# A change to a kernel

A Trainium2 kernel in raw Bass. Each change is traced through the code before it is run; then its result is given, and at the end why.

## The inputs

From the reference program:

~~~python
kernel_name = 'mk_xattn_seq_d1_seqx_r8_1af5b7'
_drawn_inputs = setup_inputs
def setup_inputs(seed: int=0):
    np.random.seed(seed)
    _w = jnp.asarray
    def _rec_inputs():
        import jax
        import jax.numpy as jnp
        _rk = jax.random.key(seed)
        x = -0.0002928 + 1 * jax.random.normal(jax.random.fold_in(_rk, 1), (16, 100, 128), jnp.float32)
        _lenS = 100 - jax.random.randint(jax.random.fold_in(_rk, 7), (16,), 0, max(1, 100 // 4) + 1, jnp.int32)
        _lenS2 = 1444 - jax.random.randint(jax.random.fold_in(_rk, 8), (16,), 0, max(1, 1444 // 4) + 1, jnp.int32)
        _ctx_1024P = jax.random.normal(jax.random.fold_in(_rk, 11), (16, 16, 128), jnp.float32)
        _ctx_1024c = jax.random.dirichlet(jax.random.fold_in(_rk, 511), 0.3 * jnp.ones((16,), jnp.float32), (16, 1444))
        _ctx_1024t = jnp.einsum('bsk,bkd->bsd', _ctx_1024c, _ctx_1024P)
        _ctx_1024t = _ctx_1024t * jax.lax.rsqrt(jnp.mean(jnp.square(_ctx_1024t)) + 1e-12) * 0.953939
        ctx_1024 = -1.39393e-06 + 0.999914 * (_ctx_1024t + 0.3 * jax.random.normal(jax.random.fold_in(_rk, 611), (16, 1444, 128), jnp.float32))
        return (x, ctx_1024)
    x, ctx_1024 = _rec_inputs()
    def _L0_xattn_setup():
        import jax, jax.numpy as jnp
        import numpy as np
        NUM_HEADS = 16
        NEG = jnp.float32(-2 ** 32 + 1)
        key = jax.random.key(seed)
        ks = jax.random.split(key, 6)
        B, S, D = (2, 256, 128)
        init = (2.0 / (D + D)) ** 0.5
        return {'queries': jax.random.normal(ks[0], (B, S, D), jnp.float32), 'keys': jax.random.normal(ks[1], (B, S, D), jnp.float32), 'values': jax.random.normal(ks[2], (B, S, D), jnp.float32), 'Wq': jax.random.normal(ks[3], (D, D), jnp.float32) * init, 'bq': jnp.zeros((D,), jnp.float32), 'Wk': jax.random.normal(ks[4], (D, D), jnp.float32) * init, 'bk': jnp.zeros((D,), jnp.float32), 'Wv': jax.random.normal(ks[5], (D, D), jnp.float32) * init, 'bv': jnp.zeros((D,), jnp.float32)}
    _L0_xattn_all = _L0_xattn_setup()
    _L0_xattn_in = {k: v for k, v in _L0_xattn_all.items() if k in ('Wq', 'bq', 'Wk', 'bk', 'Wv', 'bv')}
    del _L0_xattn_all
    return {'x': x, 'ctx_1024': ctx_1024, 'L0_xattn_Wq': _L0_xattn_in['Wq'], 'L0_xattn_bq': _L0_xattn_in['bq'], 'L0_xattn_Wk': _L0_xattn_in['Wk'], 'L0_xattn_bk': _L0_xattn_in['bk'], 'L0_xattn_Wv': _L0_xattn_in['Wv'], 'L0_xattn_bv': _L0_xattn_in['bv']}
def setup_inputs(seed=0):
    import zlib
    import numpy as np
    out = dict(_drawn_inputs(seed))
    spreads = {'L0_xattn_bq': (0.0, 0.8), 'L0_xattn_bk': (0.0, 2.0), 'L0_xattn_bv': (0.0, 0.1)}
    factors = {}
    for name, (base, spread) in spreads.items():
        noise = np.random.default_rng([zlib.crc32(name.encode()), seed]).standard_normal(out[name].shape)
        drawn = base * np.exp(spread * noise) if base else spread * noise
        out[name] = jnp.asarray(drawn.astype(out[name].dtype))
    for name, factor in factors.items():
        out[name] = (out[name] * factor).astype(out[name].dtype)
    return out
~~~

## The kernel

This version passes the check below. Parts that the changes do not touch are left out, as marked.

~~~python
from contextlib import ExitStack
import concourse.bass as bass
from concourse import mybir
F32 = mybir.dt.float32
F32R = mybir.dt.float32r
I32 = mybir.dt.int32
ALU = mybir.AluOpType
ACT = mybir.ActivationFunctionType
AX = mybir.AxisListType
P = 128
BANK = 512
SLOTS = 4
HEADS = 16
QUAD = 4
PAIR = 2
VCOLS = 32
TILE = 64
SCORE_SLOTS = 3
# ... lines 19 to 36 left out
):
    B, SQ, D = x.shape
    SK = ctxT.shape[2]
    DH = D // HEADS
    SCALE = 1.0 / DH ** 0.5
    KT = -(-SK // P)
    SKP = KT * P
    QUADS = HEADS // QUAD
    PAIRS = HEADS // PAIR
    HALVES = 2
    HALF_PAIRS = PAIRS // HALVES
    HALF_QUADS = QUADS // HALVES
# ... lines 49 to 51 left out
    TCOLS = TILE_HEADS * SQ
    QCOLS = QUAD * SQ
    PCOLS = PAIR * SQ
    VW = D + 1
    VGROUP = 3
    VGROUPS = KT // VGROUP
    KCHUNKS = SKP // BANK
    KPARTS = 4
    KCOLS = SK // KPARTS
    assert KPARTS * KCOLS == SK and KCHUNKS <= KPARTS
    QB = 4
    QGROUPS = B // QB
# ... lines 64 to 67 left out
    SPANS = 4
    SPAN = SQ // SPANS
# ... lines 70 to 75 left out
    V_BANKS = (0, 1, 2, 3)
    Q_SPREAD_BANK = 4
# ... lines 78 to 82 left out
    with ctx:
        def sb(name, shape, dt=F32):
            return ctx.enter_context(nc.sbuf_tensor(name, shape, dt))
        def sem(name):
            return ctx.enter_context(nc.semaphore(name))
        wq_sb = sb("wq_sb", [P, D])
        wk_sb = sb("wk_sb", [P, D])
        wq_mixed = sb("wq_mixed", [P, D])
        wk_mixed = sb("wk_mixed", [P, D])
        wv_sb = sb("wv_sb", [P, VW])
        bq_sb = sb("bq_sb", [P, 1])
        bk_sb = sb("bk_sb", [P, 1])
# ... lines 95 to 101 left out
        queryT = sb("queryT", [P, B * SQ])
        query_rep = sb("query_rep", [P, QUADS, B * SQ], F32R)
        query_bd = sb("query_bd", [P, 2, QUADS, TCOLS], F32R)
        k_raw = sb("k_raw", [P, SKP])
        k_cent = sb("k_cent", [P, SKP])
        k_high = sb("k_high", [P, SK], F32R)
# ... lines 108 to 114 stand in the diff
        probs = sb("probs", [P, PROB_SLOTS, HALF_QUADS, QCOLS])
        turned = sb("turned", [P, HALVES, PAIR, SPANS, VCOLS])
        inv_den = sb("inv_den", [P, HALVES, PAIR, SPANS])
# ... lines 118 to 125 stand in the diff
        ones = sb("ones", [P, P])
        bound_terms = sb("bound_terms", [P, B])
# ... lines 128 to 132 left out
        g_values = values[:, 0].rearrange("p a b c -> p (a b c)")[:, 0:KT * D].rearrange("p (n w) -> p n w", w=D)
        g_mask = probs[:].rearrange("p a b c -> p (a b c)")[:, 0:SKP]
        g_scores = probs[:].rearrange("p a b c -> p (a b c)")[0:SQ, SKP:2 * SKP]
        g_probsT = values[:, 1].rearrange("p a b c -> p (a b c)")[:, 0:KT * P].rearrange("p (n q) -> p n q", q=P)
# ... lines 137 to 145 stand in the diff
        work_ps = psum[:, SCORE_SLOTS * HALF_QUADS + 1, :]
        o_spans = o_ps.rearrange("p (h j g r) -> p h j g r", h=HALVES, j=PAIR, g=SPANS)
        first_xT_loaded = sem("first_xT_loaded")
        xT_loaded = sem("xT_loaded")
        wq_loaded = sem("wq_loaded")
        bq_loaded = sem("bq_loaded")
# ... lines 152 to 158 stand in the diff
        ones_ready = sem("ones_ready")
        table_loaded = sem("table_loaded")
        wq_permuted = sem("wq_permuted")
        wk_permuted = sem("wk_permuted")
        values_zeroed = sem("values_zeroed")
        ident_ready = sem("ident_ready")
# ... lines 165 to 171 stand in the diff
        first_q_selected = sem("first_q_selected")
        first_q_spread = sem("first_q_spread")
# ... lines 174 to 183 stand in the diff
        work_filled = sem("work_filled")
        work_free = sem("work_free")
        k_max_ready = sem("k_max_ready")
        first_k_low = sem("first_k_low")
        k_high_ready = sem("k_high_ready")
        k_cent_ready = sem("k_cent_ready")
        k_low_ready = sem("k_low_ready")
        k_replicated = sem("k_replicated")
# ... lines 192 to 204 left out
        bound_made = sem("bound_made")
        kept_counted = sem("kept_counted")
        selectors_zeroed = sem("selectors_zeroed")
        selectors_ready = sem("selectors_ready")
# ... lines 209 to 214 stand in the diff
        g_prepared = sem("g_prepared")
        g_keys_made = sem("g_keys_made")
# ... lines 217 to 222 left out
        g_copied = sem("g_copied")
        g_summed = sem("g_summed")
# ... lines 225 to 231 stand in the diff
                return 0
            skipped = KPARTS if isinstance(b, int) and b == B - 1 else 0
            return FIRST_WORKS + WORKS * (b - 1) - skipped
        def pairs_loop(eng, first, last, body):
# ... lines 236 to 238 left out
        def general_path(eng, body, after=lambda: None):
            eng.wait_ge(path_chosen, 1)
            passed = eng.value_load(bounded[0:1, 0:1], min_val=0, max_val=B)
            with eng.If(passed < B):
                with nc.Fori(0, B, engines=[eng.engine]) as b:
                    body(b)
# ... lines 245 to 252 stand in the diff
            def load_keys(b, parity):
                sp.dma_start(keyT[:, parity, 0:SK], row(ctxT, b)).then_inc(key_loaded[parity], 16)
            def replicate(parity, source, slots):
                for s in slots:
                    sp.dma_start(k_parts[s:P:SLOTS, parity, :, 0:SK].bitcast(F32),
                                 source[:].bitcast(F32)).then_inc(k_replicated, 16)
            def spread_keys(b, parity):
                sp.wait_ge(k_high_ready, b + 1)
                replicate(parity, k_high, (0, 2))
                sp.wait_ge(k_low_ready, 2 * b + 1)
# ... lines 263 to 265 left out
            def load_residual(b, parity):
                for c in range(HALF_PAIRS):
                    at = c * VCOLS
                    sp.dma_start(residual[at:at + SPAN, parity], by_spans(x, b, c)
                                 ).then_inc(residual_loaded[parity], 16)
            def store(b, parity):
                sp.wait_ge(out_ready, b + 1)
# ... lines 273 to 286 stand in the diff
                sp.dma_start(keyT[:, 0, c * BANK:end], ctxT[0][:, c * BANK:end]
                             ).then_inc(first_keys_loaded[c], 16)
# ... lines 289 to 313 stand in the diff
                    sp.wait_ge(work_filled, works_before(b) + VGROUPS)
                    load_keys(b + 3, 1 - parity)
                sp.wait_ge(out_stored, 16 * HALF_PAIRS * b)
                load_residual(b + 1, 1 - parity)
                if spread:
                    sp.wait_ge(scores_ready, UNITS * (b + 1))
                    spread_keys(b + 2, parity)
            pairs_loop(sp, 1, B - 3, batch)
            batch(B - 3, (B - 3) % 2, load=False)
            batch(B - 2, (B - 2) % 2, load=False, spread=False)
            store(B - 2, B % 2)
# ... lines 325 to 330 stand in the diff
            general_path(sp, general, lambda: sp.wait_ge(g_stored, 16 * B))
        @block.gpsimd
        def _(pool):
            nc.gpsimd.memset(quad_base[:], 1.0).then_inc(base_step, 1)
            pool.wait_ge(base_step, 1)
            nc.gpsimd.affine_select(out=quad_base[:], in_=quad_base[:], compare_op=ALU.is_equal, fill=0.0, base=0,
                                    pattern=[[-1, QUADS], [-QUADS, 32]], channel_multiplier=1).then_inc(base_step, 1)
# ... lines 338 to 343 left out
            nc.gpsimd.memset(keyT[:, :, SK:SKP], 0.0).then_inc(pads_zeroed, 1)
            nc.gpsimd.memset(wv_sb[:, D:VW], 1.0).then_inc(pads_zeroed, 1)
            nc.gpsimd.memset(ident[:], 0.0).then_inc(ident_ready, 1)
            pool.wait_ge(ident_ready, 1)
            nc.gpsimd.affine_select(out=ident[:], in_=ident[:], compare_op=ALU.not_equal, fill=1.0, base=0,
                                    pattern=[[-1, P]], channel_multiplier=1).then_inc(ident_ready, 1)
# ... lines 350 to 374 stand in the diff
            nc.scalar.activation(unused[:], ones[:, 0:1], ACT.Exp).then_inc(table_loaded, 1)
            act.wait_ge(bq_loaded, 16)
# ... lines 377 to 385 left out
            def spread_first(c, quads):
                end = min((c + 1) * BANK, SK)
                for t in quads:
                    act.wait_ge(first_k_selected, c * QUADS + t + 1)
# ... lines 390 to 414 left out
        def _(pe):
            def work(index):
                if not isinstance(index, int) or index > 0:
                    pe.wait_ge(work_free, index)
            def project_keys(bank, parity, at, to):
                for m in range(0, P, VCOLS):
                    mm = nc.tensor.matmul(bank[m:m + VCOLS, 0:to - at], wk_mixed[:, m:m + VCOLS],
                                          keyT[:, parity, at:to], start=True, stop=True)
                return mm
            def project_values(bank, parity, g, n):
                at = (g * VGROUP + n) * P
                for m in range(0, P, VCOLS):
                    mm = nc.tensor.matmul(bank[m:m + VCOLS, n * VW:(n + 1) * VW],
                                          keyT[:, parity, at + m:at + m + VCOLS], wv_sb[:], start=True, stop=True)
                return mm
            def prepare(b, parity, k, index):
                if k == 0:
                    pe.wait_ge(key_loaded[parity], 8 * (b - parity) + 16 * parity)
                work(index)
                if k < KPARTS:
                    mm = project_keys(work_ps, parity, k * KCOLS, (k + 1) * KCOLS)
                else:
# ... lines 437 to 442 stand in the diff
                    if u == 0:
                        pe.wait_ge(first_k_spread, QUADS)
                        pe.wait_ge(first_q_spread, TILE_HEADS)
                elif u == 0:
                    pe.wait_ge(k_replicated, 16 * SLOTS * b)
# ... lines 448 to 450 left out
                for n in range(HALF_QUADS):
                    t = half * HALF_QUADS + n
                    for j in range(TILES):
                        rows = slice(j * TILE, (j + 1) * TILE)
                        mm = nc.tensor.matmul(scores_ps[:, u % SCORE_SLOTS, j, n * TCOLS:(n + 1) * TCOLS],
                                              k_parts[rows, parity, t, kt * P:(kt + 1) * P],
                                              query_bd[rows, parity, t, :], start=True, stop=True)
                mm.then_inc(scores_ready, 1)
            def value_products(b, parity, u):
# ... lines 460 to 465 left out
                for c in range(HALF_PAIRS):
                    n, tile = divmod(c, TILES)
                    mm = nc.tensor.matmul(
                        o_spans[c * VCOLS:(c + 1) * VCOLS, half, :, :, 0:SPAN],
                        values[:, parity, kt, half * HALF_PAIRS + c, :],
                        probs[:, u % PROB_SLOTS, tile, n * PCOLS:(n + 1) * PCOLS].rearrange(
                            "p (j g r) -> p j g r", j=PAIR, r=SPAN),
# ... lines 473 to 483 stand in the diff
                used = works_before(b)
                side = FIRST_SIDE_WORK if first else LAST_SIDE_WORK if last else SIDE_WORK
                def next_scores(u):
                    if u < UNITS:
                        scores(b, parity, u)
                    elif not last:
                        scores(b + 1, 1 - parity, u - UNITS)
# ... lines 491 to 497 stand in the diff
                    units = range(cycle * CYCLE, (cycle + 1) * CYCLE)
                    for step in side[cycle][:-1]:
                        side_work(step)
                    for u in units:
                        next_scores(u + LEAD)
                    if first and cycle == 0:
                        pe.wait_ge(first_k_spread, KCHUNKS * QUADS)
                    for step in side[cycle][-1:]:
                        side_work(step)
                    if last and cycle == CYCLES // 2:
                        check_batches(used)
                    if last and cycle == CYCLES // 2 + 1:
# ... lines 510 to 512 left out
                return used
# ... lines 514 to 520 stand in the diff
                                 start=True, stop=True).then_inc(checks_summed, 1)
            def count_batches():
                pe.wait_ge(check_step, 4)
                nc.tensor.matmul(work_ps[0:1, 0:1], batch_checks[:, 3:4], ones[0:B, 0:1],
                                 start=True, stop=True).then_inc(checks_summed, 1)
            def project_queries(g):
                nc.tensor.matmul(psum[:, Q_BANKS[g], 0:QB * SQ], wq_mixed[:], xT_sb[:, g * QB * SQ:(g + 1) * QB * SQ],
                                 start=True, stop=True).then_inc(q_projected, 1)
            def first_scores(u):
                if u < EARLY_UNITS:
                    pe.wait_ge(first_evacuated, KCHUNKS + (u + 1) * HALF_QUADS)
                scores(0, 0, u)
            def select(bank, t, high, low, high_kind, low_kind):
                nc.tensor.matmul(bank, selectors[:, t, high_kind], high, start=True, stop=False)
                return nc.tensor.matmul(bank, selectors[:, t, low_kind], low, start=False, stop=True)
# ... lines 536 to 538 left out
            pe.wait_ge(wq_permuted, 1)
            pe.wait_ge(first_xT_loaded, 16)
            project_queries(0)
            pe.wait_ge(wk_permuted, 1)
            for c in range(KCHUNKS):
                pe.wait_ge(first_keys_loaded[c], 16)
                project_keys(psum[:, K_BANKS[c], :], 0, c * BANK, min((c + 1) * BANK, SK)).then_inc(first_projected, 1)
# ... lines 546 to 552 stand in the diff
            for g in range(1, QGROUPS):
                project_queries(g)
            def first_values(g):
                if g > 0:
                    pe.wait_ge(first_evacuated, g)
                for n in range(VGROUP):
                    mm = project_values(psum[:, V_BANKS[g], :], 0, g, n)
                mm.then_inc(first_projected, 1)
# ... lines 561 to 595 left out
            used = batch(B - 1, 1, last=True)
            def general(b):
# ... lines 598 to 608 left out
                with nc.Fori(0, HEADS, engines=[pe.engine]) as h:
# ... lines 610 to 612 left out
                    for c in range(KCHUNKS):
                        mm = nc.tensor.matmul(psum[0:SQ, c, :], g_query, g_keys[:, c * BANK:(c + 1) * BANK],
# ... lines 615 to 617 left out
                    for kt in range(KT):
                        c, m = divmod(kt, BANK // P)
                        mm = nc.tensor.transpose(psum[:, KCHUNKS + c, m * P:m * P + SQ],
# ... lines 621 to 623 left out
                    for kt in range(KT):
                        mm = nc.tensor.matmul(work_ps[0:SQ, 0:DH], g_probsT[:, kt, 0:SQ],
                                              g_values[:, kt, bass.ds(h * DH, DH)],
                                              start=(kt == 0), stop=(kt == KT - 1))
                    mm.then_inc(g_summed, 1)
            general_path(pe, general)
        @block.vector
        def _(dve):
            v = nc.vector
            def read_keys(b, c, index, before=True):
                step = KCOLS if before else BANK
                at, to = c * step, min((c + 1) * step, SK)
                filled, free, bank = (work_filled, work_free, work_ps) if before else \
                    (first_projected, first_evacuated, psum[:, K_BANKS[c], :])
                if c == 0 and before:
                    dve.wait_ge(k_high_ready, b)
                    dve.wait_ge(k_cent_ready, b)
# ... lines 641 to 664 stand in the diff
                dve.wait_ge(filled, index + 1)
                work = bank[:, 0:VGROUP * VW].rearrange("p (n w) -> p n w", w=VW)
                v.tensor_scalar(keep[:, g * VGROUP:(g + 1) * VGROUP], work[:, :, D], 0.0, None, ALU.not_equal
                                ).then_inc(keep_ready, 1)
                v.tensor_tensor(v_biased[:, g], work[:, :, 0:D],
                                bv_sb[:].unsqueeze(1).to_broadcast([P, VGROUP, D]), ALU.add
                                ).then_inc(free, 1)
            def mask_values(b, parity, g, index, before=True):
                dve.wait_ge(keep_ready, VGROUPS * b + g + 1)
                dve.wait_ge(work_free if before else first_evacuated, index + 1)
                for n in range(VGROUP):
                    kt = g * VGROUP + n
                    v.tensor_scalar(values[:, parity, kt, :, 0:PAIR * DH],
                                    v_biased[:, g, n].rearrange("p (a w) -> p a w", w=PAIR * DH),
                                    0.0, keep[:, kt:kt + 1], ALU.max, ALU.mult).then_inc(v_ready, 1)
            def finish_values(b, parity, g, index):
                read_values(b, g, index)
                mask_values(b, parity, g, index)
            def finish_keep(b, parity):
                v.tensor_copy(values[:, parity, :, :, PAIR * DH],
                              keep[:].unsqueeze(2).to_broadcast([P, KT, PAIRS])).then_inc(v_ready, 1)
                at = slice(b, b + 1) if isinstance(b, int) else bass.ds(b, 1)
# ... lines 687 to 696 left out
            def turn_outputs(b):
                dve.wait_ge(pv_done, UNITS * (b + 1))
                v.transpose(turned[:].rearrange("p h j g w -> p (h j g w)"), o_ps).then_inc(o_copied, 1)
            def finish_outputs(b, parity):
                at = slice(b, b + 1) if isinstance(b, int) else bass.ds(b, 1)
                dve.wait_ge(o_copied, b + 1)
                v.tensor_scalar(inv_den[:], turned[:, :, :, :, PAIR * DH], DEN_FLOOR, None, ALU.max).then_inc(den_read, 1)
# ... lines 704 to 707 left out
                v.tensor_tensor(i, i, row_mask[:, :, at].rearrange("p g a -> p (g a)").unsqueeze(1).to_broadcast(
                    [P, HALVES * PAIR, SPANS]), ALU.mult).then_inc(den_masked, 1)
                dve.wait_ge(den_masked, b + 1)
                for j in range(PAIR):
                    v.tensor_tensor(o_norm[:, :, :, j * DH:(j + 1) * DH], turned[:, :, j, :, j * DH:(j + 1) * DH],
                                    inv_den[:, :, j].unsqueeze(3).to_broadcast([P, HALVES, SPANS, DH]),
                                    ALU.mult).then_inc(o_half_normed, 1)
# ... lines 715 to 730 stand in the diff
                    dve.wait_ge(k_cent_ready, b + 1)
                    low_keys(k_low_ready, slice(0, SK // 2))
# ... lines 733 to 765 stand in the diff
                    finish_outputs(b - 1, 1 - parity)
                    return
                for g in range(VGROUPS):
                    finish_values(b + 1, 1 - parity, g, used + g)
                    if g < 2:
                        finish_keys(b + 1, g)
                    elif g == 2:
# ... lines 773 to 805 stand in the diff
                                selectors[:, :, Q_HIGH, :, 0].bitcast(F32).rearrange("p t (j d) -> p t j d", d=DH),
                                AX.X, ALU.add).then_inc(selectors_ready, 1)
            def mix_columns(target, source, done):
                v.tensor_copy(target[:].rearrange("d (i t) -> d i t", t=QUADS),
                              source[:].rearrange("d (t i) -> d i t", t=QUADS)).then_inc(done, 1)
            v.memset(ones[:], 1.0).then_inc(ones_ready, 1)
# ... lines 812 to 833 stand in the diff
            dve.wait_ge(k_cent_ready, 1)
            dve.wait_ge(wv_loaded, 32)
            low_keys(first_k_low, slice(0, BANK))
            read_values(0, 0, KCHUNKS, False)
            read_values(0, 1, KCHUNKS + 1, False)
            low_keys(first_k_low, slice(BANK, 2 * BANK))
            read_values(0, 2, KCHUNKS + 2, False)
            read_values(0, 3, KCHUNKS + 3, False)
            low_keys(k_low_ready, slice(2 * BANK, SK))
            dve.wait_ge(values_zeroed, 1)
# ... lines 844 to 854 stand in the diff
            batch(B - 2, (B - 2) % 2, keys=False)
            batch(B - 1, 1, last=True)
            dve.wait_ge(checks_summed, 1)
            v.tensor_reduce(batch_checks[:, 0:1], work_ps[0:B, 0:HEADS], AX.X, ALU.max).then_inc(check_step, 1)
# ... lines 859 to 867 left out
            v.tensor_copy(bounded[:], work_ps[0:1, 0:1]).then_inc(path_chosen, 1)
# ... lines 869 to 872 left out
            def general(b):
                at = bass.ds(b, 1)
# ... lines 875 to 890 left out
                with nc.Fori(0, HEADS, engines=[dve.engine]) as h:
# ... lines 892 to 900 left out
                    v.tensor_tensor(g_scores, g_scores, g_mask[0:SQ], ALU.add).then_inc(g_masked, 1)
                    dve.wait_ge(g_masked, 4 * n + 2)
                    v.tensor_reduce(g_stat[:, 0:1], g_scores[:, 0:SK], AX.X, ALU.max).then_inc(g_masked, 1)
                    dve.wait_ge(g_masked, 4 * n + 3)
                    v.memset(g_scores[:, SK:SKP], 0.0)
                    v.tensor_scalar(g_stat[:, 1:2], g_stat[:, 0:1], -1.0, None, ALU.mult).then_inc(g_masked, 1)
# ... lines 907 to 909 left out
                    for c in range(KCHUNKS):
                        m = BANK // P
                        ins = v.tensor_copy(g_probsT[:, c * m:(c + 1) * m, 0:SQ],
                                            psum[:, KCHUNKS + c, :].rearrange("p (n q) -> p n q", q=P)[:, :, 0:SQ])
                    ins.then_inc(g_copied, 1)
                    dve.wait_ge(g_summed, n + 1)
                    dve.wait_ge(g_inverted, n + 1)
# ... lines 917 to 924 stand in the diff
def kernel(**inputs):
# ... lines 926 to 947 left out
~~~

## The check

Each version is built for the chip and then run in the instruction-level simulator with its race detector on. The run must end, and the outputs must be finite and agree with the reference within bounds. A version can fail by a data race, a semaphore race, a deadlock, NaN or inf, wrong values, a read of memory that it has not written, or a refusal by the build. The simulator fills memory that was never written with NaN and refuses most reads of bytes that still belong to an earlier tile.

## Change 1, to the kernel above

~~~diff
--- before.py
+++ after.py
@@ -108,7 +108,9 @@
         k_low = sb("k_low", [P, SK], F32R)
         k_parts = sb("k_parts", [P, 2, QUADS, SKP], F32R)
         k_chunk_max = sb("k_chunk_max", [P, KPARTS])
-        k_max = sb("k_max", [P, 2])
+        k_max = sb("k_max", [P, B])
+        late_high = sb("late_high", [P, QGROUPS - 1, QB * SQ], F32R)
+        late_low = sb("late_low", [P, QGROUPS - 1, QB * SQ], F32R)
         v_biased = sb("v_biased", [P, VGROUPS, VGROUP, D])
         keep = sb("keep", [P, KT])
         values = sb("values", [P, 2, KT, PAIRS, VCOLS])
@@ -118,8 +120,7 @@
         o_norm = sb("o_norm", [P, HALVES, SPANS, PAIR * DH])
         residual = sb("residual", [P, 2, HALVES, SPANS, PAIR * DH])
         row_mask = sb("row_mask", [P, SPANS, B])
-        x_sb = sb("x_sb", [SQ, B, D])
-        q_sum = sb("q_sum", [SQ, B])
+        row_pick = turned[0:SQ].rearrange("q h j g w -> q (h j) (g w)")
         q_mask = sb("q_mask", [SQ, B])
         q_max = sb("q_max", [P, B])
         head_sum = sb("head_sum", [P, HEADS])
@@ -137,9 +138,10 @@
         g_query = turned[:].rearrange("p h j g w -> p (h j g w)")[:, 0:SQ]
         g_out = o_norm[0:SQ].rearrange("q h g e -> q (h g e)")
         g_stat = sb("g_stat", [SQ, 4])
+        g_x = v_biased[0:SQ, 0, 0, :]
         xT_sb = values[:, 1].rearrange("p a b c -> p (a b c)")[:, 0:B * SQ]
-        q_high = k_parts[:, 1, 0:QGROUPS, 0:QB * SQ]
-        q_low = k_parts[:, 1, 0:QGROUPS, QB * SQ:2 * QB * SQ]
+        q_high = k_parts[:, 1, 0, 0:QB * SQ]
+        q_low = k_parts[:, 1, 1, 0:QB * SQ]
         psum = ctx.enter_context(nc.psum_tensor("psum", [P, SCORE_SLOTS * HALF_QUADS + 2, BANK], F32))
         scores_ps = psum[:, 0:SCORE_SLOTS * HALF_QUADS, :].rearrange("p (a b) c -> p a b c", b=HALF_QUADS)
         o_ps = psum[:, SCORE_SLOTS * HALF_QUADS, :]
@@ -152,7 +154,6 @@
         bk_loaded = sem("bk_loaded")
         wk_loaded = sem("wk_loaded")
         wv_loaded = sem("wv_loaded")
-        x_loaded = sem("x_loaded")
         first_keys_loaded = [sem(f"first_keys_loaded{c}") for c in range(KCHUNKS)]
         key_loaded = [sem("even_keys_loaded"), sem("odd_keys_loaded")]
         pads_zeroed = sem("pads_zeroed")
@@ -165,7 +166,6 @@
         mask_step = sem("mask_step")
         q_projected = sem("q_projected")
         q_relued = sem("q_relued")
-        q_high_ready = sem("q_high_ready")
         q_split = sem("q_split")
         base_step = sem("base_step")
         selectors_made = sem("selectors_made")
@@ -174,10 +174,11 @@
         first_k_selected = sem("first_k_selected")
         first_k_spread = sem("first_k_spread")
         q_replicated = sem("q_replicated")
-        q_summed = sem("q_summed")
-        q_masked = sem("q_masked")
+        rows_picked = sem("rows_picked")
+        late_high_ready = sem("late_high_ready")
+        late_split = sem("late_split")
+        late_replicated = sem("late_replicated")
         q_maxed = sem("q_maxed")
-        rows_masked = sem("rows_masked")
         residual_loaded = [sem("even_residual_loaded"), sem("odd_residual_loaded")]
         first_projected = sem("first_projected")
         first_evacuated = sem("first_evacuated")
@@ -209,6 +210,7 @@
         checks_summed = sem("checks_summed")
         check_step = sem("check_step")
         path_chosen = sem("path_chosen")
+        g_x_loaded = sem("g_x_loaded")
         g_loaded = sem("g_loaded")
         g_projected = sem("g_projected")
         g_values_projected = sem("g_values_projected")
@@ -225,7 +227,8 @@
         g_head_done = sem("g_head_done")
         g_out_made = sem("g_out_made")
         g_stored = sem("g_stored")
-        FIRST_WORKS = KPARTS + VGROUPS + KPARTS
+        SUMS = 1
+        FIRST_WORKS = SUMS + KPARTS + VGROUPS + KPARTS + 1
         WORKS = VGROUPS + KPARTS
         def works_before(b):
             if isinstance(b, int) and b == 0:
@@ -245,8 +248,6 @@
                 after()
         def row(ap, b):
             return ap[b] if isinstance(b, int) else ap[bass.ds(b, 1)].rearrange("a p n -> (a p) n")
-        def x_rows(b):
-            return x_sb[:, b, :] if isinstance(b, int) else x_sb[:, bass.ds(b, 1), :].rearrange("q a d -> q (a d)")
         block = ctx.enter_context(nc.Block())
         @block.sync
         def _(sp):
@@ -273,14 +274,6 @@
                 for c in range(HALF_PAIRS):
                     at = c * VCOLS
                     sp.dma_start(by_spans(out, b, c), residual[at:at + SPAN, parity]).then_inc(out_stored, 16)
-            def spread_masks():
-                sp.wait_ge(q_masked, 1)
-                sp.wait_ge(pads_zeroed, 4)
-                for c in range(HALF_PAIRS):
-                    for g in range(SPANS):
-                        at = c * VCOLS
-                        sp.dma_start(row_mask[at:at + SPAN, g, :], q_mask[g * SPAN:(g + 1) * SPAN, :]
-                                     ).then_inc(rows_masked, 16)
             sp.dma_start(wk_sb[:], Wk).then_inc(wk_loaded, 16)
             for c in range(KCHUNKS):
                 end = min((c + 1) * BANK, SK)
@@ -289,25 +282,29 @@
             sp.dma_start(wv_sb[:, 0:D], Wv).then_inc(wv_loaded, 16)
             sp.dma_start(bv_sb[:], bv.to_broadcast([P, D])).then_inc(wv_loaded, 16)
             load_keys(1, 1)
-            sp.dma_start(x_sb[:], x.rearrange("b q d -> q b d")).then_inc(x_loaded, 16)
-            sp.wait_ge(q_relued, 2)
-            for ready, count, source, slots in ((q_high_ready, 1, q_high, (0, 1)), (q_split, 3, q_low, (2, 3))):
+            sp.wait_ge(pads_zeroed, 4)
+            sp.wait_ge(first_evacuated, KCHUNKS)
+            load_residual(0, 0)
+            load_residual(1, 1)
+            for ready, count, source, slots in ((q_relued, 2, q_high, (0, 1)), (q_split, 2, q_low, (2, 3))):
                 sp.wait_ge(ready, count)
                 for n in slots:
-                    sp.dma_start(query_rep[n:P:SLOTS].rearrange("p t (g n) -> p t g n", n=QB * SQ).bitcast(F32),
+                    sp.dma_start(query_rep[n:P:SLOTS, :, 0:QB * SQ].bitcast(F32),
                                  source.bitcast(F32)).then_inc(q_replicated, 16)
             sp.wait_ge(first_evacuated, KCHUNKS + VGROUPS)
             load_keys(2, 0)
             sp.wait_ge(first_q_selected, 1)
             sp.wait_ge(q_replicated, 16 * SLOTS)
             spread_keys(1, 1)
-            spread_masks()
-            load_residual(0, 0)
-            load_residual(1, 1)
-            sp.wait_ge(work_filled, KPARTS + VGROUPS)
+            sp.wait_ge(work_filled, SUMS + KPARTS + VGROUPS)
             load_keys(3, 1)
             sp.wait_ge(scores_ready, UNITS)
             spread_keys(2, 0)
+            for ready, source, slots in ((late_high_ready, late_high, (0, 1)), (late_split, late_low, (2, 3))):
+                sp.wait_ge(ready, 1)
+                for n in slots:
+                    sp.dma_start(query_rep[n:P:SLOTS, :, QB * SQ:].bitcast(F32),
+                                 source[:].rearrange("p g n -> p (g n)").bitcast(F32)).then_inc(late_replicated, 16)
             def batch(b, parity, load=True, spread=True):
                 store(b - 1, 1 - parity)
                 if load:
@@ -325,6 +322,7 @@
             store(B - 1, 1 - B % 2)
             sp.wait_ge(out_stored, 16 * HALF_PAIRS * B)
             def general(b):
+                sp.dma_start(g_x, row(x, b)).then_inc(g_x_loaded, 16)
                 sp.dma_start(keyT[:, 0, 0:SK], row(ctxT, b)).then_inc(g_loaded, 16)
                 sp.wait_ge(g_out_made, b + 1)
                 sp.dma_start(row(out, b), g_out).then_inc(g_stored, 16)
@@ -350,25 +348,29 @@
             pool.wait_ge(ident_ready, 2)
             nc.gpsimd.memset(values[:, 0, :, :, PAIR * DH + 1:], 0.0).then_inc(values_zeroed, 1)
             nc.gpsimd.memset(k_parts[:, :, :, SK:SKP].bitcast(F32), 0.0).then_inc(pads_zeroed, 1)
-            nc.gpsimd.memset(residual[:], 0.0)
-            nc.gpsimd.memset(row_mask[:], 0.0).then_inc(pads_zeroed, 1)
+            nc.gpsimd.memset(residual[:], 0.0).then_inc(pads_zeroed, 1)
+            nc.gpsimd.memset(row_pick, 1.0).then_inc(rows_picked, 1)
+            pool.wait_ge(rows_picked, 1)
+            nc.gpsimd.affine_select(out=row_pick, in_=row_pick, compare_op=ALU.is_equal, fill=0.0, base=0,
+                                    pattern=[[-SPAN, SPANS], [0, HALF_PAIRS], [-1, VCOLS]], channel_multiplier=1
+                                    ).then_inc(rows_picked, 1)
             pool.wait_ge(first_evacuated, KCHUNKS + VGROUPS)
-            pool.wait_ge(q_projected, QGROUPS)
+            pool.wait_ge(work_filled, SUMS)
             nc.gpsimd.memset(values[:, 1, :, :, PAIR * DH + 1:], 0.0).then_inc(values_zeroed, 1)
         @block.scalar
         def _(act):
-            act.dma_start(wq_sb[:], Wq).then_inc(wq_loaded, 16)
+            act.dma_start(bk_sb[:], bk.rearrange("(t i) o -> i t o", t=QUADS), allow_slow_non_contiguous=True
+                          ).then_inc(bk_loaded, 16)
             act.dma_start(xT_sb[:, 0:QB * SQ].rearrange("p (b q) -> p b q", b=QB), xT[:, 0:QB, :]
                           ).then_inc(first_xT_loaded, 16)
+            act.dma_start(wq_sb[:], Wq).then_inc(wq_loaded, 16)
             act.dma_start(bq_sb[:], bq.rearrange("(t i) o -> i t o", t=QUADS), allow_slow_non_contiguous=True
                           ).then_inc(bq_loaded, 16)
-            act.dma_start(bk_sb[:], bk.rearrange("(t i) o -> i t o", t=QUADS), allow_slow_non_contiguous=True
-                          ).then_inc(bk_loaded, 16)
             act.dma_start(xT_sb[:, QB * SQ:].rearrange("p (b q) -> p b q", q=SQ), xT[:, QB:, :]
                           ).then_inc(xT_loaded, 16)
             def relu_queries(g):
                 act.wait_ge(q_projected, g + 1)
-                for target in (queryT[:, g * QB * SQ:(g + 1) * QB * SQ], q_high[:, g, :])[0:2 if g == 0 else 1]:
+                for target in (queryT[:, g * QB * SQ:(g + 1) * QB * SQ], q_high)[0:2 if g == 0 else 1]:
                     nc.scalar.activation(target, psum[:, Q_BANKS[g], 0:QB * SQ], ACT.Relu, bias=bq_sb[:]
                                          ).then_inc(q_relued, 1)
             act.wait_ge(ones_ready, 1)
@@ -437,6 +439,19 @@
                     for n in range(VGROUP):
                         mm = project_values(work_ps, parity, k - KPARTS, n)
                 mm.then_inc(work_filled, 1)
+            def sum_queries(index):
+                work(index)
+                for b in range(B):
+                    mm = nc.tensor.matmul(work_ps[0:SQ, b:b + 1], xT_sb[:, b * SQ:(b + 1) * SQ], ones[:, 0:1],
+                                          start=True, stop=True)
+                mm.then_inc(work_filled, 1)
+            def pick_rows(index):
+                work(index)
+                pe.wait_ge(rows_picked, 2)
+                for g in range(SPANS):
+                    mm = nc.tensor.matmul(work_ps[:, g * B:(g + 1) * B], row_pick[:, g, :], q_mask[:],
+                                          start=True, stop=True)
+                mm.then_inc(work_filled, 1)
             def scores(b, parity, u):
                 kt, half = divmod(u, HALVES)
                 if isinstance(b, int) and b == 0:
@@ -473,11 +488,12 @@
                         start=(u == 0), stop=(kt == KT - 1), skip_group_check=True)
                 mm.then_inc(pv_done, 1)
             NEXT, AFTER = 1, 2
+            SUM, ROWS = -1, -2
             KEYS = tuple((c, AFTER) for c in range(KPARTS))
             VALUES = tuple((KPARTS + g, NEXT) for g in range(VGROUPS))
             SIDE_WORK = tuple((step,) for step in VALUES + KEYS)
-            FIRST_SIDE_WORK = (((0, NEXT),), ((1, NEXT), (2, NEXT)), ((3, NEXT), VALUES[0]), VALUES[1:2], VALUES[2:3],
-                               (VALUES[3], KEYS[0]), KEYS[1:3], KEYS[3:4])
+            FIRST_SIDE_WORK = (((SUM, NEXT), (0, NEXT)), ((1, NEXT), (2, NEXT)), ((3, NEXT), VALUES[0]), VALUES[1:2],
+                               VALUES[2:3], (VALUES[3], KEYS[0]), KEYS[1:3], (KEYS[3], (ROWS, NEXT)))
             LAST_SIDE_WORK = ((),) * CYCLES
             assert CYCLES == len(SIDE_WORK) == len(FIRST_SIDE_WORK) == len(LAST_SIDE_WORK)
             def batch(b, parity, first=False, last=False, keys=True):
@@ -491,7 +507,13 @@
                 def side_work(step):
                     nonlocal used
                     k, ahead = step
-                    if keys or ahead == NEXT:
+                    if k == SUM:
+                        sum_queries(used)
+                        used = used + 1
+                    elif k == ROWS:
+                        pick_rows(used)
+                        used = used + 1
+                    elif keys or ahead == NEXT:
                         prepare(b + ahead, (parity + ahead) % 2, k, used)
                         used = used + 1
                 for cycle in range(CYCLES):
@@ -514,7 +536,7 @@
             def check_batches(used):
                 pe.wait_ge(selectors_ready, 1)
                 work(used)
-                pe.wait_ge(bound_made, B)
+                pe.wait_ge(bound_made, 1)
                 nc.tensor.matmul(work_ps[0:B, 0:HEADS], bound_terms[:], head_sum[:], start=True, stop=True)
                 pe.wait_ge(kept_counted, B)
                 nc.tensor.matmul(work_ps[0:B, HEADS:HEADS + 1], kept_keys[:], ones[:, 0:1],
@@ -546,7 +568,7 @@
             pe.wait_ge(selectors_made, 1)
             pe.wait_ge(q_split, 1)
             for t in range(QUADS):
-                mm = select(psum[:, Q_SPREAD_BANK, t * SQ:(t + 1) * SQ], t, q_high[:, 0, 0:SQ], q_low[:, 0, 0:SQ],
+                mm = select(psum[:, Q_SPREAD_BANK, t * SQ:(t + 1) * SQ], t, q_high[:, 0:SQ], q_low[:, 0:SQ],
                             Q_HIGH, Q_LOW)
             mm.then_inc(first_q_selected, 1)
             pe.wait_ge(xT_loaded, 16)
@@ -641,24 +663,28 @@
                 dve.wait_ge(filled, index + 1)
                 v.tensor_scalar(k_raw[:, at:to], bank[:, 0:to - at], bk_sb[:], None,
                                 ALU.add, ALU.max, accum_out=k_chunk_max[:, c:c + 1]).then_inc(free, 1)
-            def max_keys(b, parity, used, before=True):
+            def of_batch(ap, b):
+                return ap[:, b:b + 1] if isinstance(b, int) else ap[:, bass.ds(b, 1)]
+            def max_keys(b, used, before=True):
                 dve.wait_ge(work_free if before else first_evacuated, used)
-                v.tensor_reduce(k_max[:, parity:parity + 1], k_chunk_max[:, 0:KPARTS if before else KCHUNKS],
+                v.tensor_reduce(of_batch(k_max, b), k_chunk_max[:, 0:KPARTS if before else KCHUNKS],
                                 AX.X, ALU.max).then_inc(k_max_ready, 1)
                 dve.wait_ge(k_max_ready, 2 * b + 1)
-                v.tensor_scalar(k_max[:, parity:parity + 1], k_max[:, parity:parity + 1], 0.0, None, ALU.max
+                v.tensor_scalar(of_batch(k_max, b), of_batch(k_max, b), 0.0, None, ALU.max
                                 ).then_inc(k_max_ready, 1)
                 dve.wait_ge(k_max_ready, 2 * b + 2)
-            def center_keys(target, parity, done):
-                v.tensor_scalar(target[:, 0:SK], k_raw[:, 0:SK], 0.0, k_max[:, parity:parity + 1], ALU.max, ALU.subtract
+            def center_keys(target, b, done):
+                v.tensor_scalar(target[:, 0:SK], k_raw[:, 0:SK], 0.0, of_batch(k_max, b), ALU.max, ALU.subtract
                                 ).then_inc(done, 1)
             def low_keys(done, at=slice(0, SK)):
                 v.tensor_tensor(k_low[:, at], k_cent[:, at], k_high[:, at].bitcast(F32), ALU.subtract
                                 ).then_inc(done, 1)
-            def bound_scores(b, parity):
-                at = slice(b, b + 1) if isinstance(b, int) else bass.ds(b, 1)
-                v.tensor_tensor(bound_terms[:, at], k_max[:, parity:parity + 1], q_max[:, at], ALU.mult
-                                ).then_inc(bound_made, 1)
+            def bound_scores():
+                v.tensor_reduce(q_max[:], queryT[:].rearrange("p (b q) -> p b q", b=B), AX.X, ALU.max
+                                ).then_inc(q_maxed, 1)
+                dve.wait_ge(q_maxed, 1)
+                dve.wait_ge(k_max_ready, 2 * B)
+                v.tensor_tensor(bound_terms[:], k_max[:], q_max[:], ALU.mult).then_inc(bound_made, 1)
             def read_values(b, g, index, before=True):
                 filled, free, bank = (work_filled, work_free, work_ps) if before else \
                     (first_projected, first_evacuated, psum[:, V_BANKS[g], :])
@@ -715,16 +741,12 @@
                 dve.wait_ge(o_half_normed, PAIR * (b + 1))
                 dve.wait_ge(residual_loaded[parity], 8 * HALF_PAIRS * (b - parity) + 16 * HALF_PAIRS)
                 v.tensor_tensor(residual[:, parity], residual[:, parity], o_norm[:], ALU.add).then_inc(out_ready, 1)
-            def split_keys(b, parity, used):
-                max_keys(b, parity, used)
-                if not isinstance(b, int) or b > 1:
-                    turn_outputs(b - 2)
-                if isinstance(b, int) and b == 1:
-                    dve.wait_ge(first_k_selected, KCHUNKS * QUADS)
-                else:
-                    dve.wait_ge(k_replicated, 16 * SLOTS * (b - 1))
-                center_keys(k_high, parity, k_high_ready)
-                center_keys(k_cent, parity, k_cent_ready)
+            def split_keys(b, used):
+                max_keys(b, used)
+                turn_outputs(b - 2)
+                dve.wait_ge(k_replicated, 16 * SLOTS * (b - 1))
+                center_keys(k_high, b, k_high_ready)
+                center_keys(k_cent, b, k_cent_ready)
             def finish_keys(b, part):
                 if part == 0:
                     dve.wait_ge(k_high_ready, b + 1)
@@ -733,33 +755,38 @@
                 else:
                     low_keys(k_low_ready, slice(SK // 2, SK))
             def first_batch():
-                read_keys(1, 0, 0)
-                max_queries()
-                for c in range(1, KPARTS):
-                    read_keys(1, c, c)
-                split_keys(1, 1, KPARTS)
+                mask_queries(0)
+                used = SUMS
+                for c in range(KPARTS):
+                    read_keys(1, c, used + c)
+                used = used + KPARTS
+                max_keys(1, used)
+                dve.wait_ge(first_k_selected, KCHUNKS * QUADS)
+                center_keys(k_high, 1, k_high_ready)
+                read_values(1, 0, used)
+                center_keys(k_cent, 1, k_cent_ready)
+                dve.wait_ge(values_zeroed, 2)
+                mask_values(1, 1, 0, used)
                 finish_keys(1, 0)
+                read_values(1, 1, used + 1)
                 finish_keys(1, 1)
-                dve.wait_ge(values_zeroed, 2)
-                used = KPARTS
-                for g in range(VGROUPS):
-                    finish_values(1, 1, g, used + g)
-                    if g in (0, 1):
-                        sum_queries(g)
-                    elif g == 2:
-                        mask_queries()
+                mask_values(1, 1, 1, used + 1)
+                finish_values(1, 1, 2, used + 2)
                 dve.wait_ge(mask_step, 1 + QUAD)
                 dve.wait_ge(q_replicated, 16 * SLOTS)
                 spread_queries(1, 1)
+                finish_values(1, 1, 3, used + 3)
                 finish_keep(1, 1)
-                bound_scores(0, 0)
-                bound_scores(1, 1)
-                sum_heads()
                 used = used + VGROUPS
-                for c in range(KPARTS):
-                    read_keys(2, c, used + c)
-                split_keys(2, 0, used + KPARTS)
-                dve.wait_ge(rows_masked, 16 * HALF_PAIRS * SPANS)
+                read_keys(2, 0, used)
+                high_queries()
+                read_keys(2, 1, used + 1)
+                read_keys(2, 2, used + 2)
+                low_late_queries()
+                read_keys(2, 3, used + 3)
+                used = used + KPARTS
+                read_rows(used)
+                split_keys(2, used)
             def batch(b, parity, last=False, keys=True):
                 used = works_before(b)
                 if last:
@@ -773,33 +800,33 @@
                         finish_outputs(b - 1, 1 - parity)
                 spread_queries(b + 1, 1 - parity)
                 finish_keep(b + 1, 1 - parity)
-                bound_scores(b + 1, 1 - parity)
                 used = used + VGROUPS
                 if keys:
                     for c in range(KPARTS):
                         read_keys(b + 2, c, used + c)
-                    split_keys(b + 2, parity, used + KPARTS)
+                    split_keys(b + 2, used + KPARTS)
                 else:
+                    bound_scores()
+                    sum_heads()
                     turn_outputs(b)
-            def sum_queries(part):
-                rows = slice(part * B // 2, (part + 1) * B // 2)
-                dve.wait_ge(x_loaded, 16)
-                v.tensor_reduce(q_sum[:, rows], x_sb[:, rows], AX.X, ALU.add).then_inc(q_summed, 1)
-            def mask_queries():
-                dve.wait_ge(q_summed, 2)
-                v.tensor_scalar(q_mask[:], q_sum[:], 0.0, None, ALU.not_equal).then_inc(q_masked, 1)
-            def max_queries():
-                v.tensor_reduce(q_max[:], queryT[:].rearrange("p (b q) -> p b q", b=B), AX.X, ALU.max
-                                ).then_inc(q_maxed, 1)
-                dve.wait_ge(q_maxed, 1)
-            def low_queries(groups, at):
-                relued = queryT[:].rearrange("p (g n) -> p g n", n=QB * SQ)
-                v.tensor_tensor(q_low[:, groups, at], relued[:, groups, at], q_high[:, groups, at].bitcast(F32),
-                                ALU.subtract).then_inc(q_split, 1)
+            def mask_queries(index):
+                dve.wait_ge(work_filled, index + 1)
+                v.tensor_scalar(q_mask[:], work_ps[0:SQ, 0:B], 0.0, None, ALU.not_equal).then_inc(work_free, 1)
+            def read_rows(index):
+                dve.wait_ge(work_filled, index + 1)
+                v.tensor_copy(row_mask[:].rearrange("p g b -> p (g b)"), work_ps[:, 0:SPANS * B]).then_inc(work_free, 1)
+            def low_first_queries(at):
+                v.tensor_tensor(q_low[:, at], queryT[:, at], q_high[:, at].bitcast(F32), ALU.subtract
+                                ).then_inc(q_split, 1)
             def high_queries():
-                v.tensor_copy(q_high[:, 1:QGROUPS, :],
-                              queryT[:].rearrange("p (g n) -> p g n", n=QB * SQ)[:, 1:QGROUPS, :]
-                              ).then_inc(q_high_ready, 1)
+                dve.wait_ge(q_relued, 1 + QGROUPS)
+                v.tensor_copy(late_high[:].rearrange("p g n -> p (g n)"), queryT[:, QB * SQ:]
+                              ).then_inc(late_high_ready, 1)
+            def low_late_queries():
+                dve.wait_ge(late_high_ready, 1)
+                v.tensor_tensor(late_low[:].rearrange("p g n -> p (g n)"), queryT[:, QB * SQ:],
+                                late_high[:].rearrange("p g n -> p (g n)").bitcast(F32), ALU.subtract
+                                ).then_inc(late_split, 1)
             def sum_heads():
                 dve.wait_ge(selectors_made, 1)
                 v.tensor_reduce(head_sum[:].rearrange("p (t j) -> p t j", t=QUADS),
@@ -812,22 +839,22 @@
             v.memset(selectors[:].bitcast(F32), 0.0).then_inc(selectors_zeroed, 1)
             dve.wait_ge(base_step, 2)
             dve.wait_ge(selectors_zeroed, 1)
+            dve.wait_ge(wk_loaded, 16)
+            mix_columns(wk_mixed, wk_sb, wk_permuted)
+            dve.wait_ge(wq_loaded, 16)
+            mix_columns(wq_mixed, wq_sb, wq_permuted)
             for kind, copies in ((Q_HIGH, slice(0, 2)), (Q_LOW, slice(2, 4)),
                                  (K_HIGH, slice(0, SLOTS, 2)), (K_LOW, slice(1, SLOTS, 2))):
                 ins = v.tensor_copy(selectors[:, :, kind, :, copies],
                                     quad_base[:].unsqueeze(3).to_broadcast([P, QUADS, 32, 2]))
             ins.then_inc(selectors_made, 1)
-            dve.wait_ge(wq_loaded, 16)
-            mix_columns(wq_mixed, wq_sb, wq_permuted)
-            dve.wait_ge(wk_loaded, 16)
-            mix_columns(wk_mixed, wk_sb, wk_permuted)
             dve.wait_ge(bk_loaded, 16)
             read_keys(0, 0, 0, False)
             dve.wait_ge(q_relued, 2)
-            low_queries(slice(0, 1), slice(0, SQ))
+            low_first_queries(slice(0, SQ))
             for c in range(1, KCHUNKS):
                 read_keys(0, c, c, False)
-            max_keys(0, 0, KCHUNKS, False)
+            max_keys(0, KCHUNKS, False)
             center_keys(k_high, 0, k_high_ready)
             center_keys(k_cent, 0, k_cent_ready)
             dve.wait_ge(k_high_ready, 1)
@@ -844,11 +871,7 @@
             for g in range(VGROUPS):
                 mask_values(0, 0, g, KCHUNKS + g, False)
             finish_keep(0, 0)
-            dve.wait_ge(q_relued, 1 + QGROUPS)
-            high_queries()
-            low_queries(slice(0, 1), slice(SQ, QB * SQ))
-            dve.wait_ge(q_high_ready, 1)
-            low_queries(slice(1, QGROUPS), slice(0, QB * SQ))
+            low_first_queries(slice(SQ, QB * SQ))
             first_batch()
             pairs_loop(dve, 1, B - 3, batch)
             batch(B - 3, (B - 3) % 2)
@@ -917,8 +940,9 @@
                     v.tensor_scalar(g_out[:, bass.ds(h * DH, DH)], work_ps[0:SQ, 0:DH], g_stat[:, 3:4], None,
                                     ALU.mult).then_inc(g_head_done, 1)
                 dve.wait_ge(g_head_done, HEADS * (b + 1))
+                dve.wait_ge(g_x_loaded, 16 * (b + 1))
                 v.scalar_tensor_tensor(out=g_out, in0=g_out, scalar=q_mask[:, at],
-                                       in1=x_rows(b),
+                                       in1=g_x,
                                        op0=ALU.mult, op1=ALU.add).then_inc(g_out_made, 1)
                 dve.wait_ge(g_stored, 16 * (b + 1))
             general_path(dve, general)
~~~

### Trace

1. The hunks in order:
- Buffers: k_max becomes [P, 16]. late_high and late_low, each [P, 3, 400], are added. x_sb and q_sum go. row_pick is a view of turned[0:100], and g_x a view of v_biased.
- q_high and q_low shrink to group 0, in k_parts[:,1,0] and k_parts[:,1,1].
- Semaphores: x_loaded, q_high_ready, q_summed, q_masked and rows_masked go. rows_picked, late_high_ready, late_split, late_replicated and g_x_loaded come.
- FIRST_WORKS goes from 12 to 14.
- SP: spread_masks goes, residual loads move earlier, and query_rep is filled in two parts (columns 0:400, then 400:1600).
- Pool: builds row_pick, and its second values memset waits on work_filled. ACT: loads are reordered.
- PE: sum_queries and pick_rows use work_ps (bank 7), and the bound_made wait falls from B to 1.
- DVE: per-batch k_max, a single bound_scores, a reordered first_batch, and late query splits.
- General path: x arrives by DMA.

2. Work counts. PE order in batch 0 is SUM at index 0, keys of batch 1 at 1..4, values at 5..8, keys of batch 2 at 9..12, ROWS at 13. DVE runs `mask_queries(0)`, read_keys at 1..4, values at 5..8, read_keys at 9..12 and `read_rows(used)` at 13. FIRST_WORKS = 1+4+4+4+1 = 14, so batch 1 starts at 14 on both engines. SP waits `work_filled, SUMS + KPARTS + VGROUPS` = 9, after the last value work. The counts agree.

3. Does values[:,1] lose xT_sb before the sums read it? Pool waits `work_filled, SUMS` before its memset, and mask_values(1,1,..) follows `values_zeroed, 2`. PE matmuls complete in program order by the Trainium skill's TensorE page, so the query projections are finished too. Closed.

4. Is ones ready for sum_queries? ACT waits ones_ready before its relus. DVE waits `q_relued, 2` before the first q_split, and PE waits `q_split, 1`. The chain reaches the memset.

5. row_pick is [100, 4, 128] and its pattern counts are 4×4×32 = 512 elements, equal to the tile's free size. It selects q = 25g + r. Rows r = 25..31 pick up neighbours' mask values, but stores take only `residual[at:at + SPAN, parity]`, 25 rows per block. PE waits `rows_picked, 2`. At index 13, work_free ≥ 13 covers the q_mask write. turned is next overwritten by turn_outputs(0) in split_keys(2), after read_rows waited work_filled 14. The alias holds.

6. Residual zeroing: pads_zeroed reaches 4 only with the residual memset, and load_residual follows `sp.wait_ge(pads_zeroed, 4)`. row_mask is now written in full, 128 × 64 values, by read_rows. No unwritten byte remains there.

7. k_max: column b is written by max_keys(b). bound_scores runs once, in batch(B-2) with keys=False, after `k_max_ready, 2 * B` = 32. Column 15 comes from DVE batch 13. bound_made reaches 1 and check_batches asks for 1. sum_heads runs in the same place, ahead of the PE wait on selectors_ready. No cycle appears.

8. First part of query_rep. q_high is complete at q_relued 2 and q_low at q_split 2. Four DMAs raise q_replicated to 64. DVE waits `q_replicated, 16 * SLOTS` before spread_queries(1, 1), and SP waits the same before spread_keys(1, 1) overwrites k_parts[:,1]. Columns 0:400 hold batches 0..3, so spread_queries for batches 1, 2 and 3 read landed data.

9. Second part of query_rep. DVE writes late_high and signals late_high_ready, then late_low and late_split. SP waits each at 1 and issues four DMAs into `query_rep[n:P:SLOTS, :, QB * SQ:]`, each ending `.then_inc(late_replicated, 16)`, for 64 in all. Source [128, 1200] and destination [32, 4, 1200] have equal counts. Who waits for those 64?

10. late_replicated is a new name, so unchanged lines cannot use it. Among changed lines it occurs twice: its declaration and that then_inc. The DVE batch body still goes from the finish_values loop straight to `spread_queries(b + 1, 1 - parity)`. In batch(3) that is batch 4, whose query columns are 400:500, written only by the late DMAs. Formerly all 1600 columns were covered by the q_replicated wait; now that wait covers only 0:400.

11. Could another wait order them indirectly? SP issues the late DMAs before its batch loop and never waits on their completion. Later SP DMAs (stores, key loads, k_replicated spreads) carry their own semaphores. The Trainium skill's DMA page says completion is not FIFO per issuing engine and that nothing orders DMAs across the 16 engines; only the full semaphore count, not an intermediate value, shows that all data landed. So a later k_replicated or key_loaded count proves nothing about the late writes. From batch 4 onward the reads of query_rep are unordered with the DMA writes. In time the DMAs probably land long before, so values might be right, but a race detector works on ordering.

12. Remaining places. SUM runs in `side[cycle][:-1]` of cycle 0, ahead of `pe.wait_ge(first_k_spread, KCHUNKS * QUADS)`, while all earlier work_ps writes in batch 0 came after it. If the first key spread used bank 7, ACT's read would be exposed; the spread banks are in left-out lines, so this stays open. Space: x_sb and q_sum free 8256 bytes per partition; 9600 plus 56 are added, growth of about 1.4 KB. In the general path, g_x waits `g_x_loaded, 16 * (b + 1)`.

13. Counts, aliases and the single bound all close. The fault met is the missing wait for the late DMA writes of query_rep, present on every schedule, with the bank 7 order a second possible conflict of the same kind. The forecast is a data race.

Verdict before the run: it fails with a data race (chance of passing: 7 in 100).

### Result

The version failed with a data race.

~~~text
PsumBankConflict: PSUM bank conflict (core 0): Activation READ(psum) and the earlier PE WRITE(psum) both use PSUM bank 7, partitions 0-31, and nothing orders them: the earlier instruction is PE instruction #128 and engine Activation is only synchronized with PE instructions through #117.
Prior Instruction I-1023 :  PE Matmult out=[dt.float32@psum_set+3594:[[4096, 100], [1, 1]]] in=[dt.float32@ones_set:[[128, 128], [1, 1]], dt.float32@values_set+4072:[[6144, 128], [1, 100]]] start_tensor_calc=True stop_tensor_calc=True tile_size=(128, 128) tile_position=(0, 0) 
Current Instruction I-408 : ACT Activation wait:S[first_k_selected]>=12 out=[dt.float32r@k_parts_set+5632:[[12288, 128], [1, 420]]] in=[dt.float32@psum_set+3584:[[4096, 128], [1, 420]], 0, 1, 0] func=ActivationFunctionType.Copy  update:S[first_k_spread]++1
~~~

## Trying a fix

Step 12 named this conflict: PE #128 is a `sum_queries` matmul, running before the `first_k_spread` wait, while ACT's read after `first_k_selected` 12 still uses bank 7. SUM must follow that wait. Steps 9 to 11 found the unawaited `late_replicated`; DVE must wait for all 64.

~~~diff
--- before.py
+++ after.py
@@ -493,5 +493,5 @@
             VALUES = tuple((KPARTS + g, NEXT) for g in range(VGROUPS))
             SIDE_WORK = tuple((step,) for step in VALUES + KEYS)
-            FIRST_SIDE_WORK = (((SUM, NEXT), (0, NEXT)), ((1, NEXT), (2, NEXT)), ((3, NEXT), VALUES[0]), VALUES[1:2],
+            FIRST_SIDE_WORK = (((SUM, NEXT),), ((0, NEXT), (1, NEXT), (2, NEXT)), ((3, NEXT), VALUES[0]), VALUES[1:2],
                                VALUES[2:3], (VALUES[3], KEYS[0]), KEYS[1:3], (KEYS[3], (ROWS, NEXT)))
             LAST_SIDE_WORK = ((),) * CYCLES
@@ -799,4 +799,5 @@
                     elif g == 2:
                         finish_outputs(b - 1, 1 - parity)
+                dve.wait_ge(late_replicated, 16 * SLOTS)
                 spread_queries(b + 1, 1 - parity)
                 finish_keep(b + 1, 1 - parity)
~~~

SUM alone in cycle 0 is the last step, so it follows the full `first_k_spread` wait; indices 0 to 13 and eight cycles stay. DVE reaches the new wait after `finish_keys(2, 1)`, and SP needs only that and earlier signals to issue the late DMAs, so no cycle appears. Main risks are left-out waits and another ordering fault in the moved buffers or the general path. A pass is more likely than not. Chance of passing: 77 in 100.

The patched version passed the check.

The run confirms the patched schedule, though not on a chip. SUM now follows the `first_k_spread` wait, which cures the bank 7 fault and moves `(0, NEXT)` into cycle 1. No run tested the second hunk alone, and "DVE must wait for all 64" is more than the code calls for: DVE's `k_replicated` wait at 192 already orders the late writes if, as is likely, both sets of DMAs use the same 16 engines. That hunk adds order.

## Why change 1 failed

Two engines must not use one PSUM bank and quadrant at once: the Trainium skill's PSUM page gives this as `PSUM_COLLISION`. Before the change, the single step of cycle 0 fell in `side[cycle][-1:]`, so `pe.wait_ge(first_k_spread, KCHUNKS * QUADS)`, 3 × 4 = 12, stood before the first `work_ps` write of batch 0's side work. `work(0)` adds no wait, and the scores wait only for `QUADS` = 4 spreads.

On a chip the overlap could collide, or the sums could overwrite selected keys before ACT copies them. The harm depends on timing.

The trace in hindsight. The trace reached the outcome by a wrong cause: step 13 blames "the missing wait for the late DMA writes". Step 12 named the real conflict but left it open on unprinted spread banks, and step 13 ranked it second; the message settles it.

Step 11, "proves nothing about the late writes", is false. In DVE's batch 2, `split_keys(b + 2, used + KPARTS)` waits `k_replicated` at 64 × 3 = 192, which needs `spread_keys(3, ...)`, issued by SP after the late DMAs. Batch 3 reads the first late columns after that wait. The Trainium skill's DMA page orders each increment after earlier writes on its engine, across its queues. With 32 and 128 partitions, k is likely 16 for both DMAs.

So step 11's "unordered" and step 13's "present on every schedule" fail, and the patched version's `late_replicated` wait is likely more order than needed.

Step 5, "pick up neighbours' mask values", fails for g = 3: q reaches 100 and above, past the last row, so those rows get zeros.

To carry over. When a step is added to a schedule sliced as `[:-1]` and `[-1:]` around a wait, check which side each step now falls on and whether a PSUM bank or other memory that the step uses relied on that wait. Before blaming an unwaited DMA, follow later DMAs from the same issuing engine whose full count is waited for; they order its writes only if they run on every engine that it used.
